# A change to a kernel

A Trainium2 kernel in raw Bass. Each change is traced through the code before it is run; then its result is given, and at the end why.

## The inputs

From the reference program:

~~~python
kernel_name = 'mk_hybrid_d1_jaxref_r8_73b810'
~~~

The reference program's inputs, by name, type and shape:

~~~text
L0_attn_a_x: float32 [8, 512, 128]
L0_attn_a_in_proj_w: float32 [4, 384, 128]
L0_attn_a_in_proj_b: float32 [4, 384]
L0_attn_a_out_proj_w: float32 [4, 128, 128]
L0_attn_a_out_proj_b: float32 [4, 128]
L0_attn_a_ffn1_w: float32 [4, 512, 128]
L0_attn_a_ffn1_b: float32 [4, 512]
L0_attn_a_ffn2_w: float32 [4, 128, 512]
L0_attn_a_ffn2_b: float32 [4, 128]
L0_attn_a_ln1_w: float32 [4, 128]
L0_attn_a_ln1_b: float32 [4, 128]
L0_attn_a_ln2_w: float32 [4, 128]
L0_attn_a_ln2_b: float32 [4, 128]
L0_attn_a_final_w: float32 [128]
L0_attn_a_final_b: float32 [128]
L0_attn_b_W_q: float32 [128, 128]
L0_attn_b_W_k: float32 [128, 128]
L0_attn_b_W_v: float32 [128, 128]
L0_attn_b_W_o: float32 [128, 128]
L0_ffn_centroids: float32 [8, 128]
L0_ffn_Wp: float32 [128, 128]
L0_ffn_bp: float32 [128]
L0_ffn_W1: float32 [8, 128, 512]
L0_ffn_b1: float32 [8, 512]
L0_ffn_W2: float32 [8, 512, 128]
L0_ffn_b2: float32 [8, 128]
~~~

## The kernel

This version passes the check below. Parts that the changes do not touch are left out, as marked.

~~~python
import math
from contextlib import ExitStack
import numpy as np
import concourse.bass as bass
from concourse import mybir
F32 = mybir.dt.float32
BF16 = mybir.dt.bfloat16
ALU = mybir.AluOpType
ACT = mybir.ActivationFunctionType
AX = mybir.AxisListType
P = 128
D = 128
T = 512
TT = T // P
# ... lines 15 to 24 left out
NPART = 3
ROW_ALIBI = NPART * NPART * HD
N_ALIBI = 12
ROW_MAX = 96
ROWS = ROW_MAX + NPART
LOADS = 2 * NPART
PAIRS = H // 2
QUADS = H // 4
CPP = 5
CHUNKS = PAIRS * CPP
CPQ = 2 * CPP
SUB = P // 4
SUBS = T // SUB
APQ = SUBS // 2 + 1
A_CHUNKS = QUADS * APQ
# ... lines 40 to 45 stand in the diff
MP_C, MP_WP, MP_BP, MP_B1, MP_N = 0, 8, 136, 137, 137 + 32
STREAMS = ((4, 4), (6, 2))
GROUPS = 2
TILE = 256
CAPS = tuple(n * T for streams in STREAMS for n in streams)
GTILES = tuple((2 * n + E * (TILE - 1)) // TILE for n in CAPS)
GROWS = tuple(E * n + (k - 2 * n // TILE) * TILE for n, k in zip(CAPS, GTILES))
GBASE = (0, GROWS[0], 0, GROWS[2])
LIST_ROWS = max(GROWS[0] + GROWS[1], GROWS[2] + GROWS[3])
FIRST = (GTILES[0], GTILES[2])
ETILES = GTILES[0] + GTILES[1]
assert ETILES == GTILES[2] + GTILES[3]
WN = 2 * FT * P + FT + D
# ... lines 59 to 66 stand in the diff
HEAD_LAG, HEAD_RATE = 8, 2.1
def _plain(eng):
    eng.get_value_cache().nocache = True
def hybrid_kernel(nc, x, apack, fpack, final, bpack, mpack, b2e, w1e, w2e,
                  alibi, rope, out, part_scr):
    ctx = ExitStack()
    with ctx:
        def sb(name, shape, dt=F32):
            return ctx.enter_context(nc.sbuf_tensor(name, shape, dt))
        def sem(name):
            return ctx.enter_context(nc.semaphore(name))
        xs = sb("xs", [P, JOBS * TT, D])
        ident = sb("ident", [P, P])
        ident_b = sb("ident_b", [P, P], BF16)
        mask_a = sb("mask_a", [P, P], BF16)
# ... lines 82 to 121 left out
        mx = sb("mx", [P, QUADS, APQ, SUBS])
# ... lines 123 to 149 left out
        before = sb("before", [P, E + 1, E])
# ... lines 151 to 207 left out
        a_ready = sem("a_ready")
        a_used = sem("a_used")
# ... lines 210 to 272 left out
                self.k += 1
                assert self.k <= self.each
                if wait:
                    self.eng.wait_ge(self.s, self.base + self.k)
            def end(self):
                assert self.k == self.each, (self.k, self.each)
        def tiles(buf, J):
            if isinstance(J, int):
                return buf[:, J * TT:(J + 1) * TT, :]
            return buf[:, bass.ds(J * TT, TT), :]
        def tile1(buf, J, t):
            if isinstance(J, int):
                return buf[:, J * TT + t, :]
            return buf[:, bass.ds(J * TT + t, 1), :].rearrange("p a d -> p (a d)")
        def a_parts(k):
# ... lines 288 to 296 stand in the diff
        def position(b, i, pos, jobs, job_a, job_b, extras):
            ja, ca = divmod((i + 1) * CHUNKS + pos + SKEW, CHUNKS)
            for what, rel, at in extras:
                if at == (pos, 0) and 0 <= i + rel < jobs:
                    what(b, i + rel)
            if 0 <= ja < jobs and job_a:
                job_a(b, ja, ca)
            if 0 <= i < jobs and job_b:
                job_b(b, i, pos)
            for what, rel, at in extras:
                if at == (pos, 1) and 0 <= i + rel < jobs:
                    what(b, i + rel)
        def order(encoder, rope, tile, finish):
            for n in range(-2 * CHUNKS, ENC * CHUNKS):
                encoder(n // CHUNKS, n % CHUNKS)
            tiles_order(0, lambda n: encoder(ENC + n // CHUNKS, n % CHUNKS), tile, finish,
                        lambda n: rope(-2 + n // CHUNKS, n % CHUNKS))
            for n in range(JOBS * CHUNKS):
                rope(n // CHUNKS, n % CHUNKS)
            tiles_order(1, lambda n: rope(JOBS + n // CHUNKS, n % CHUNKS), tile, finish, None)
        def tiles_order(round_, tail, tile, finish, head):
            p = 0
            for h in range(2 * FIRST[round_]):
                while p < min(2 * CHUNKS, TAIL_LEAD + TAIL_RATE[round_] * h):
# ... lines 321 to 332 left out
            while head and n < 2 * CHUNKS:
# ... lines 334 to 336 left out
        ENC = LAYERS * JOBS
        CLEARED = ENC + JOBS
        def ln_init(j):
            return [0, 2, 4, 5, 7, 8, 10, 11][j]
        def ln_index(b, j):
            if isinstance(b, int):
                if b == ENC:
                    return LN_B + j
                if j < 4:
                    return [1, 3, 6, 9][j]
            return b + j + JOBS
        LN_B = JOBS + ENC
        XT_B = ENC
        def slot_loads(round_, k):
            return round_ * len(range(k, ETILES, DEEP))
        def first_of_group(S):
            return S % JOBS in (0, STREAMS[S // JOBS][0])
        def last_of_group(S):
            return S % JOBS in (STREAMS[S // JOBS][0] - 1, JOBS - 1)
        def group(S):
            return GROUPS * (S // JOBS) + (S % JOBS >= STREAMS[S // JOBS][0])
        ROUTE = ENC - JOBS
        COMBINE_FROM, COMBINE_EVERY, COMBINE_BESIDE = (7, 12), (6, 6), (1, 4)
        GATHER_BESIDE = {1 + 6 * S + at: (S, k) for S in range(5) for k, at in enumerate((0, 1, 3, 4))}
        COMBINE = {1: (-2, 27), 2: (-1, 8), 3: (-1, 28), 4: (1, 15), 5: (2, 15), 6: (3, 15), 7: (4, 15)}
        GATHER = {1: (-2, 15, 1), 2: (-2, 36, 1), 3: (-1, 16, 1), 4: (0, 16, 5), 5: (1, 18, 5), 6: (2, 18, 5), 7: (3, 18, 5)}
        def spread(j):
            return ROUTE <= j < ENC - 2
# ... lines 365 to 371 stand in the diff
                          else 34 if n < 33 else 37), 1))
        def rope_at(n):
            at = 26 if n == 0 else 27 + n if n <= 28 else 30 + n
            return (-1 - at // CHUNKS, (at % CHUNKS, 1))
        def gather_buffer(S):
            return 0 if 4 <= S < JOBS else S % 2
        def gathers(S):
            return sum(gather_buffer(n) == gather_buffer(S) for n in range(S + 1))
        def beside(round_, i):
            return round_ == 0 and i >= FIRST[0]
        def one_bank(round_, i):
            return round_ == 0 and i >= FIRST[0] - 3
        def bank_of_results(round_, i):
            return bankY[0 if one_bank(round_, i) else (round_ * ETILES + i) % 2]
        @block.tensor
        def _(pe):
# ... lines 388 to 401 left out
            def route_transposes(S):
                pe.wait_ge(rxn_ready, S + 1)
                if S < JOBS:
                    i = ROUTE + S + 2
# ... lines 406 to 425 left out
            def route_ranks(S):
                pe.wait_ge(sel_ready, S + 1)
                if S < JOBS:
                    i = ROUTE + S + 3
                    pe.wait_ge(v_ready, min(i + 3, ENC))
                    pe.wait_ge(mT_ready, min(i + 1, ENC))
                    pe.wait_ge(gelu_done, FT * min(i - 1, ENC))
                else:
                    i = S - JOBS + 2
                    pe.wait_ge(v_ready, ENC + min(i + 3, JOBS))
                    pe.wait_ge(mT_ready, ENC + min(i + 1, JOBS))
                first = first_of_group(S)
                ranks = bankF[:, 0:TT * E].rearrange("p (t e) -> p t e", t=TT)
                mm(ranks, lower_b[:], sel_b[:], start=True, stop=False)
                for d in range(1, TT):
                    last = mm(ranks[:, d:TT, :], ones_b[:], sel_b[:, 0:TT - d, :], start=False,
                              stop=(first and d == TT - 1))
                if not first:
                    for t in range(TT):
                        last = mm(ranks[:, t, :], ones_b[:], selsum_b[:, (S - 1) % 2, :], start=False, stop=(t == TT - 1))
                if last_of_group(S):
                    last = mm(bankF[:, 64:64 + E], ones_b[:], selsum_b[:, S % 2, :], start=True, stop=True)
                last.then_inc(rank_made, 1)
            def attention(base, jobs, rope_job):
                def xt(b, j):
# ... lines 451 to 456 left out
                    transposes(xn_ready, ln_index(b, j), xt_ready)
                def project(b, j, k):
                    if k == 0:
                        pe.wait_ge(xnT_ready, b + j + 1)
                        if j % 4 == 0:
                            pe.wait_ge(apack_loaded, 4 * (b + j) + 16)
                    else:
                        pe.wait_ge(qk_ready, 2 * (b + j) + 1)
                    mm4(bankF[:], ap_sb[:, k * D:(k + 1) * D], xnT[:]).then_inc(proj_ready, 1)
                def project_rope(b, j, k):
                    if k == 0:
                        pe.wait_ge(xnT_ready, XT_B + j + 1)
                    else:
                        pe.wait_ge(rproj_used, ROPE_EACH * j + k)
                    mm4(bankF[:], bp_sb[:, k * D:(k + 1) * D], xnT[:]).then_inc(rproj_ready, 1)
                def project_v(b, j):
                    if rope_job:
                        pe.wait_ge(rproj_used, ROPE_EACH * (j + 1))
                        wv = bp_sb[:, 4 * D:5 * D]
                    else:
                        pe.wait_ge(qk_ready, 2 * (b + j) + 2)
                        wv = ap_sb[:, 2 * D:3 * D]
                    for t in range(TT):
# ... lines 480 to 486 stand in the diff
                        pe.wait_ge(stack_loaded[quad], LOADS * 16 * (b + j + 1))
                    if n == 0 and j == 0 and rope_job:
                        pe.wait_ge(ey_added, FIRST[0])
                    if b + j > 0 or n >= 3:
                        pe.wait_ge(a_used, A_CHUNKS * (b + j) + n - 2)
                    Q, K, bk = QS[j % 2], KS[j % 2], bankA[n % 3]
                    col, ends = 0, []
                    for i in a_parts(k):
                        w = (i + 1) * SUB
                        for h in range(4):
                            mm(bk[h * SUB:(h + 1) * SUB, col:col + w], Q[0:ROW_MAX, 4 * quad + h, i * SUB:(i + 1) * SUB],
                               K[0:ROW_MAX, 4 * quad + h, 0:w], start=(col == 0), stop=False)
                        col += w
                        ends.append(col // SUB - 1)
# ... lines 501 to 506 left out
                def pass_b(b, j, c):
                    pair, k = divmod(c, CPP)
# ... lines 509 to 512 left out
                    if j > 0 or c >= 2:
                        pe.wait_ge(exp_done, CHUNKS * (b + j) + c - 1)
                    Q, K, bk = QS[j % 2], KS[j % 2], bankB[c % 2]
                    for n, (h, col, t) in enumerate(B_CHUNKS[k]):
                        hh, w = 2 * pair + h, T - t * P
                        last = mm4(bk[:, col:col + w], K[0:ROWS, hh, t * P:(t + 1) * P], Q[0:ROWS, hh, t * P:T],
                                   start=(n == 0 or b + j < CLEARED), stop=(b + j < CLEARED))
                    if b + j >= CLEARED:
# ... lines 521 to 525 left out
                def pv(b, j, g, tiles_of_keys):
                    if tiles_of_keys[0] == 0:
                        if b + j < CLEARED:
                            pe.wait_ge(future_cleared, 4 * (QUADS * (b + j) + g) + 3)
                        else:
                            pe.wait_ge(exp_done, CHUNKS * (b + j) + CPQ * (g + 1))
                        if g == 0:
                            pe.wait_ge(v_ready, b + j + 1)
                        if j > 0 or g > 0:
                            pe.wait_ge(ot_done, QUADS * (b + j) + g)
                    if tiles_of_keys[-1] == TT - 1 and b + j < CLEARED:
                        pe.wait_ge(future_cleared, 4 * (QUADS * (b + j) + g + 1))
                    for kt in tiles_of_keys:
                        for h in range(4):
                            last = mm(bankPV[32 * h:32 * h + HD + 1, kt * P:T], V[(b + j) % 3][:, kt, 4 * g + h, :],
                                      Pq[g % 2][:, h, KT_COL[kt]:KT_COL[kt] + T - kt * P],
                                      start=(kt == 0), stop=(kt == TT - 1))
                    if kt == TT - 1:
                        last.then_inc(pv_done, 1)
                def ot_transposes(b, j, t):
                    if t == 0:
                        pe.wait_ge(ot_done, QUADS * (b + j + 1))
                        if rope_job and j > 0:
                            pe.wait_ge(route_step, COUNTED * (JOBS + j - 1) + 1)
                        if j > 0:
                            pe.wait_ge(x_added if rope_job else f_added, 2 * (b + j) - 1)
                    else:
                        pe.wait_ge(norm_done, TT * (b + j) + t)
                    for g in range(QUADS):
                        last = nc.tensor.transpose(bankR[:, g * P:(g + 1) * P], OT[:, g, t * P:(t + 1) * P], ident[:])
                    last.then_inc(otT_ready, 1)
                def attn_transposes(b, j):
# ... lines 558 to 561 left out
                def out_project(b, j):
# ... lines 563 to 569 left out
                def max_transposes(b, j):
# ... lines 571 to 582 left out
                def ffn_xt(b, j):
                    if j > ROUTE:
                        pe.wait_ge(route_step, COUNTED * (j - ROUTE - 1) + 1)
                    transposes(fxn_ready, b + j, fxt_ready)
                def ffn_up(b, j, ft):
                    if ft == 0:
                        pe.wait_ge(fxnT_ready, b + j + 1)
                    if ft >= 2:
                        pe.wait_ge(gelu_done, FT * (b + j) + ft - 1)
                    mm4(bankG[ft][:], fp_sb[:, FP_W1 + ft * P:FP_W1 + (ft + 1) * P], xnT[:]).then_inc(h_ready, 1)
                def ffn_down(b, j, t):
                    if t == 0:
                        pe.wait_ge(gelu_done, FT * (b + j + 1))
                    for ft in range(FT):
                        last = mm4(bankR[:, t * D:(t + 1) * D], fhT[:, ft, t * P:(t + 1) * P],
                                   fp_sb[:, FP_W2 + ft * D:FP_W2 + (ft + 1) * D],
# ... lines 599 to 637 stand in the diff
                return lambda i, pos: position(base, i, pos, jobs, pass_a, pass_b, extras)
            def rows_to_columns(round_, i):
                n = round_ * ETILES + i
                pe.wait_ge(w_loaded[i % DEEP], 2 * 16 * (slot_loads(round_, i % DEEP) + i // DEEP + 1))
                if i == 0:
                    jobs = ENC + round_ * JOBS
                    pe.wait_ge(a_used, A_CHUNKS * jobs)
                    pe.wait_ge(exp_done, CHUNKS * jobs)
                if n >= 1:
                    pe.wait_ge(exT_ready, n)
                for h in range(2):
                    last = nc.tensor.transpose(bankX[beside(round_, i)][:, h * P:(h + 1) * P], xrows[i % DEEP][:, h, :], ident[:])
                last.then_inc(ex_ready, 1)
            def up(round_, i):
                n = round_ * ETILES + i
# ... lines 653 to 693 left out
        def _(act):
# ... lines 695 to 703 left out
            def attention(base, jobs, rope_job):
                def xnt(b, j):
# ... lines 706 to 713 left out
                def evac_qk(b, j, k):
                    if k == 0 and j % 4 == 0:
                        A(bqs[:], ap_sb[:, AP_COL + 2:AP_COL + 3], ACT.Copy, scale=1.0 / math.sqrt(HD)).then_inc(bqs_ready, 4)
                        act.wait_ge(bqs_ready, b + j + 4)
                    act.wait_ge(proj_ready, 3 * (b + j) + k + 1)
                    if k == 0 and j >= 1:
                        act.wait_ge(p3_ready, 2 * (b + j))
                    if k == 0:
                        A(qk[:, 0, :], bankF[:], ACT.Identity, bias=bqs[:], scale=1.0 / math.sqrt(HD)).then_inc(qk_ready, 1)
                    else:
                        A(qk[:, 1, :], bankF[:], ACT.Identity,
                          bias=ap_sb[:, AP_COL + 3:AP_COL + 4]).then_inc(qk_ready, 1)
                def exps(b, j, c):
                    pair, k = divmod(c, CPP)
                    g = pair // 2
                    if c % CPQ == 0 and (j > 0 or g >= 2):
# ... lines 730 to 733 left out
                    act.wait_ge(b_ready, CHUNKS * (b + j) + c + 1)
                    bk = bankB[c % 2]
                    h0 = 2 * (pair % 2)
                    if k < 4:
                        dst = Pq[g % 2][:, h0 + k // 2, (k % 2) * T:(k % 2) * T + T]
                        src = bk[:]
                    else:
                        dst = Pq[g % 2][:, h0:h0 + 2, 2 * T:PCOLS]
                        src = bk[:].rearrange("p (h c) -> p h c", h=2)
                    A(dst, src, ACT.Exp).then_inc(exp_done, 1)
                def evac_ot(b, j, g):
                    act.wait_ge(pv_done, QUADS * (b + j) + g + 1)
                    if g == 0 and j > 0:
                        act.wait_ge(otT_ready, TT * (b + j))
                    A(OT[:, g, :], bankPV[:], ACT.Copy).then_inc(ot_done, 1)
# ... lines 749 to 761 stand in the diff
                      scale=fp_sb[:, FP_COL:FP_COL + 1]).then_inc(fxnT_ready, 1)
                def ffn_gelu(b, j):
                    if j >= 1:
                        act.wait_ge(y_ready, b + j)
                    for ft in range(FT):
                        act.wait_ge(h_ready, FT * (b + j) + ft + 1)
# ... lines 768 to 774 stand in the diff
                else:
                    route = ((route_columns, 18), (route_squares, 20))
                    extras += [(lambda b, j, what=what: what(j - ROUTE) if j >= ROUTE else None, -2, (pos, 1))
                               for what, pos in route]
                return lambda i, pos: position(base, i, pos, jobs, None, exps, extras)
            act.wait_ge(const_done, N_CONST)
            act.wait_ge(load_const, 16 * 3)
            def columns(round_, i):
                n = round_ * ETILES + i
                if i == 0:
                    act.wait_ge(pv_done, QUADS * (ENC + round_ * JOBS))
                act.wait_ge(ex_ready, n + 1)
                A(xcols[n % 2], bankX[beside(round_, i)][:, 0:TILE], ACT.Copy).then_inc(exT_ready, 1)
            def tile(round_, i, half_tile):
                n = round_ * ETILES + i
# ... lines 790 to 804 left out
        def _(dve):
# ... lines 806 to 992 left out
            def route_layernorm(S):
                M = S % JOBS
                if S < JOBS:
                    dve.wait_ge(f_added, 2 * (ROUTE + M + 1))
# ... lines 997 to 1018 left out
            def rope_ln():
                dve.wait_ge(combined, 1)
                ln_stats(ln_index(ENC, 0), 0)
                dve.wait_ge(xt_ready, XT_B)
                dve.wait_ge(fxt_ready, ENC)
                ln_apply(ln_index(ENC, 0), 0)
            def first_layernorms():
# ... lines 1026 to 1029 left out
                ln_stats(ln_index(0, 0), 0)
                ln_apply(ln_index(0, 0), 0)
            def attention(base, jobs, rope_job):
# ... lines 1033 to 1036 left out
                def lns(b, j):
                    if rope_job:
                        dve.wait_ge(combined, j + 1)
                    ln_stats(ln_index(b, j), stream(b, j))
                def lna(b, j):
# ... lines 1042 to 1045 left out
                    ln_apply(ln_index(b, j), stream(b, j))
                def first_ln(b, j, n):
                    k = 2 * j + n
                    if isinstance(b, int) and 0 < k < JOBS:
                        dve.wait_ge(x_loaded[1], 16)
                        ln_stats(ln_init(k), k)
                        ln_apply(ln_init(k), k, in_place=True)
                        dve.wait_ge(xn_ready, ln_init(k) + 1)
# ... lines 1054 to 1058 left out
                def split2(b, j, k):
                    dve.wait_ge(r1_ready, 2 * (b + j) + k + 1)
                    v.tensor_copy(parts[:, k, 1, :], resid[:, k, :]).then_inc(p2_ready, 1)
# ... lines 1062 to 1071 left out
                        v.tensor_tensor(rtmp[:, k, :], bankF[:], rope_sb[:, 2 * k + 1, :],
                                        ALU.mult).then_inc(rproj_used, 1)
                        dve.wait_ge(rproj_used, ROPE_EACH * j + n + 1)
                        v.tensor_tensor(qk[:, k, :], qk[:, k, :], rtmp[:, k, :], ALU.add).then_inc(qk_ready, 1)
                        split1(b, j, k)
                def take_v(b, j):
                    dve.wait_ge(proj_ready, (3 * ENC + j + 1) if rope_job else 3 * (b + j) + 3)
                    dst = V[(b + j) % 3][:, :, :, 0:HD]
                    src = bankF[:].rearrange("p (t h d) -> p t h d", t=TT, h=H)
                    if b + j >= 3:
                        dve.wait_ge(pv_done, QUADS * (b + j - 2))
                    if rope_job:
                        v.tensor_copy(dst, src).then_inc(v_ready, 1)
                    else:
                        bias = ap_sb[:, AP_BV:AP_BV + D].rearrange("p (h d) -> p h d", h=H)
# ... lines 1087 to 1093 stand in the diff
                    w = sum(i + 1 for i in a_parts(k))
                    src = bankA[n % 3][:, 0:w * SUB].rearrange("p (n c) -> p n c", c=SUB)
                    v.tensor_reduce(mx[:, quad, k, 0:w], src, axis=AX.X, op=ALU.max).then_inc(a_used, 1)
                def negate_split(b, j):
                    ch = Chain(dve, max_step, b + j, 4)
                    dve.wait_ge(a_used, A_CHUNKS * (b + j + 1))
                    for k in range(APQ):
                        lo = 0
                        for i in a_parts(k):
                            last = v.tensor_reduce(mneg[:, i, :], mx[:, :, k, lo:lo + i + 1], axis=AX.X, op=ALU.max, negate=True)
                            lo += i + 1
                    ch.link(last)
                    part = [mparts[:, :, a * QUADS:(a + 1) * QUADS] for a in range(NPART)]
                    if j >= 1:
                        dve.wait_ge(mT_made, b + j)
                    if b + j < CLEARED:
# ... lines 1110 to 1118 left out
                def evac_max(b, j):
# ... lines 1120 to 1124 left out
                def normalise(b, j, t):
                    dve.wait_ge(otT_ready, TT * (b + j) + t + 1)
                    heads = bankR[:].rearrange("p (h c) -> p h c", h=H)
                    ch = Chain(dve, norm_step, TT * (b + j) + t, 1)
                    ch.link(v.reciprocal(rl[:], heads[:, :, HD]))
                    ch.end()
                    if t == 0 and j > 0:
                        dve.wait_ge(attnT_made, b + j)
                    v.tensor_tensor(attn[:, t, :].rearrange("p (h d) -> p h d", h=H), heads[:, :, 0:HD],
                                    rl[:].unsqueeze(2).broadcast_to([P, H, HD]), ALU.mult).then_inc(norm_done, 1)
                def add_x(b, j):
# ... lines 1136 to 1145 left out
                def ffn_lns(b, j):
                    dve.wait_ge(x_added, 2 * (b + j + 1))
                    ln_stats(b + j, stream(b, j), fln_step)
                def ffn_lna(b, j):
                    ln_apply(b + j, stream(b, j), frstd_ready, fxn_ready)
                def ffn_add(b, j):
                    dve.wait_ge(y_ready, b + j + 1)
                    rows = tiles(xs, stream(b, j))
                    y = bankR[:].rearrange("p (t d) -> p t d", t=TT)
                    v.tensor_tensor(rows, rows, y, ALU.add).then_inc(f_added, 1)
                    dve.wait_ge(f_added, 2 * (b + j) + 1)
                    b2 = fp_sb[:, FP_B2:FP_B2 + D].unsqueeze(1).broadcast_to([P, TT, D])
                    v.tensor_tensor(rows, rows, b2, ALU.add).then_inc(f_added, 1)
                extras = []
                if rope_job:
                    extras += [(lambda b, j, n=n: rotate(b, j, n), 2, (4 + 2 * n, 1)) for n in range(4)]
                    extras += [(lambda b, j: split2(b, j, 0), 2, (11, 1)), (take_v, 2, (13, 1)),
# ... lines 1163 to 1176 stand in the diff
                    extras += [(lambda b, j, n=n: route(JOBS + j, n), *rope_at(n)) for n in range(STEPS)]
                    extras += [(lambda b, j, S=S, i=i: combine(S) if j == i + 2 else None, 2, (pos, 1))
                               for S, (i, pos) in COMBINE.items()]
                else:
                    extras += [(lambda b, j, n=n: route(j - ROUTE, n) if spread(j) else None, *spread_at(n)) for n in range(STEPS)]
                    extras += [(lambda b, j, what=what: what(j - ROUTE) if j >= ROUTE else None, -2, (pos, 1))
                               for what, pos in ((route_layernorm, 0), (final_apply, 3), (second_layernorm, 7), (route_apply, 15))]
                    extras += [(lambda b, j, n=n: route(j - ROUTE, n) if dense(j) else None, *dense_at(n)) for n in range(STEPS)]
                return lambda i, pos: position(base, i, pos, jobs, maxima, None, extras)
            def add_bias(round_, i):
                n = round_ * ETILES + i
                dve.wait_ge(ey_ready, n + 1)
                if n >= 3:
                    dve.wait_ge(y_stored[n % 3], 16 * (n // 3))
                v.tensor_tensor(yrows[n % 3], bank_of_results(round_, i)[:, 0:2 * D].rearrange("p (h d) -> p h d", h=2),
# ... lines 1192 to 1197 left out
            def finish(round_, q):
                S, at = divmod(q - COMBINE_FROM[round_], COMBINE_EVERY[round_])
                if at == 0 and 0 <= S < COMBINE_BESIDE[round_]:
# ... lines 1201 to 1235 left out
        def _(pool):
            g = nc.gpsimd
            def rsqrt(n, steps=ln_step, done=rstd_ready):
                pool.wait_ge(steps, 3 * n + 3)
                g.tensor_tensor(rstd[:], veps[:], mhalf[:], ALU.pow).then_inc(done, 1)
# ... lines 1241 to 1256 left out
            rsqrt(ln_init(0))
# ... lines 1258 to 1284 left out
            def first_ln(b, j, n):
                k = 2 * j + n
                if isinstance(b, int) and 0 < k < JOBS:
                    rsqrt(ln_init(k))
# ... lines 1289 to 1337 left out
            def attention(base, jobs, rope_job):
# ... lines 1339 to 1343 left out
                    n = 2 * (b + j) + k
                    pool.wait_ge(p2_ready, n + 1)
                    g.tensor_tensor(parts[:, k, 2, :], resid[:, k, :], parts[:, k, 1, :],
                                    ALU.subtract).then_inc(p3_ready, 1)
                def clear_future(b, j, pair):
                    pool.wait_ge(exp_done, CHUNKS * (b + j) + CPP * (pair + 1))
                    h0 = 2 * (pair % 2)
                    rows = Pq[(pair // 2) % 2][:, h0:h0 + 2, :]
                    for n, blocks in ((6, rows.rearrange("p h (n c) -> p (h n) c", c=T)[:, :, 0:P]),
                                      (2, rows[:, :, KT_COL[3]:KT_COL[3] + P])):
                        g.affine_select(out=blocks, in_=blocks, compare_op=ALU.is_ge, fill=0.0, base=0,
                                        pattern=[[0, n], [1, P]],
                                        channel_multiplier=-1).then_inc(future_cleared, 1)
                extras = []
                extras += [(lambda b, j, pair=pair: clear_future(b, j, pair), 0,
# ... lines 1359 to 1365 stand in the diff
                        init_stack(1)
# ... lines 1367 to 1373 stand in the diff
                             (lambda S: picked_root(S) if spread(ROUTE + S) else None, -3, 12))
                    for k in range(TT):
                        route += ((lambda S, k=k: scatter(S, (2 * k, 2 * k + 1)) if dense(ROUTE + S) else None, -2, 35 + k),)
                    for c, at in enumerate(SPREAD):
                        route += ((lambda S, c=c: scatter(S, (c,)) if spread(ROUTE + S) else None, -3, at),)
                    extras += [(lambda b, j, what=what: what(j - ROUTE) if j >= ROUTE else None, rel, (pos, 1))
                               for what, rel, pos in route]
                else:
                    route = ((lambda S: route_rsqrt(JOBS + S), -1, 20), (norm_root, -1, 26), (picked_root, -2, 15)) + tuple(
                        (lambda S, c=c: scatter(S, (c,)), -2, at) for c, at in enumerate(ROPE_SPREAD))
                    extras += [(lambda b, j, what=what: what(JOBS + j), rel, (pos, 1))
                               for what, rel, pos in route]
                    extras += [(lambda b, j, S=S, i=i, k=k: gather(S, k) if j == i + 2 else None, 2, (pos + each * k, 1))
                               for S, (i, pos, each) in GATHER.items() for k in range(TT)]
                return lambda i, pos: position(base, i, pos, jobs, None, None, extras)
            def tile(round_, i, half_tile):
                pass
            def finish(round_, q):
# ... lines 1392 to 1398 left out
                if round_ == 0 and q == COMBINE_FROM[0]:
                    rsqrt(ln_index(ENC, 0))
# ... lines 1401 to 1407 left out
            rsqrt(ln_index(0, 0))
# ... lines 1409 to 1416 left out
        def _(sp):
# ... lines 1418 to 1425 left out
            def attention(base, jobs, rope_job):
# ... lines 1427 to 1443 left out
                def load(b, j, q):
                    if q == 0:
                        sp.wait_ge(parts_stored, 32 * (b + j + 1))
                        if rope_job and j == 0:
                            sp.wait_ge(alibi_cleared, 32)
                        if isinstance(b, int) and b == 0 and j < 2:
                            sp.wait_ge(alibi_loaded[j], 32)
                    if j >= 2:
                        sp.wait_ge(b_ready, CHUNKS * (b + j - 2) + CPQ * (q + 1))
                    heads = slice(q * 4 * T, (q + 1) * 4 * T)
                    for n in range(NPART):
                        src = part_scr[j % 2, 0, n].rearrange("(d h) t -> d (h t)", d=HD)[:, heads]
                        sp.dma_start(QS[j % 2][n * 24:(n + 1) * 24, 4 * q:4 * q + 4, :],
                                     src.unsqueeze(0).broadcast_to([NPART, HD, 4 * T])).then_inc(stack_loaded[q], 16)
                        src = part_scr[j % 2, 1].rearrange("a (d h) t -> (a d) (h t)", d=HD)[:, heads]
                        sp.dma_start(KS[j % 2][n * 24:(n + 1) * 24, 4 * q:4 * q + 4, :],
                                     src).then_inc(stack_loaded[q], 16)
                def load_max(b, j):
                    sp.wait_ge(mT_ready, b + j + 1)
                    for s in range(TT):
# ... lines 1464 to 1470 stand in the diff
                        rows = e_pack.rearrange("e p f -> p e f")
                        for dst, src in ((rows[:, :, 0:FT * P], w1e.rearrange("p (e f) -> p e f", e=E)),
                                         (rows[:, :, FT * P:2 * FT * P], w2e.rearrange("p (e f) -> p e f", e=E)),
                                         (rows[:, :, 2 * FT * P:2 * FT * P + FT],
                                          mpack[:, MP_B1:MP_N].rearrange("p (e f) -> p e f", e=E)),
                                         (rows[:, :, WN - D:WN], b2e.unsqueeze(0).broadcast_to([P, E, D]))):
                            sp.dma_start(dst, src).then_inc(e_packed, 16)
                def residual(b, j):
                    if j >= ROUTE:
                        M = j - ROUTE
                        if M >= 1:
                            sp.wait_ge(rfin_step, 3 * M)
                        sp.dma_start(rtmp[:, 0, :].rearrange("p (t d) -> p t d", t=TT),
                                     xv[:, M * TT:(M + 1) * TT, :]).then_inc(xr_loaded, 16)
# ... lines 1485 to 1494 left out
                return lambda i, pos: position(base, i, pos, jobs, None, None, extras)
            def load_tile(round_, i):
                g, slot = int(i >= FIRST[round_]), i % DEEP
                at = i - g * FIRST[round_]
                if round_ == 0 and i == 0:
                    sp.wait_ge(e_packed, 64)
                if at == 0:
# ... lines 1502 to 1508 left out
                e = sp.value_load(table[g][0:1, 0, at:at + 1], min_val=0, max_val=E - 1)
                r = sp.value_load(table[g][0:1, 1, at:at + 1], min_val=0, max_val=LIST_ROWS - TILE)
# ... lines 1511 to 1539 left out
def kernel(**inputs):
# ... lines 1541 to 1574 left out
    pos = np.arange(T)
    hi, lo = (pos // 8 * 8).astype(f), (pos % 8).astype(f)
    alibi = np.zeros((3, N_ALIBI, H, T), f)
    for n, s in enumerate((s1, s2, s3)):
        for m, p in enumerate((hi, lo)):
# ... lines 1580 to 1582 left out
    at = np.minimum(pos, 255).astype(f)
    theta = (10000.0 ** (-2.0 * np.arange(HD // 2, dtype=f) / HD)).astype(f)
    ang = at[None, :] * theta[:, None]
    cos, sin = np.cos(ang).astype(f), np.sin(ang).astype(f)
    dim = np.repeat(np.arange(HD), H)
    C, S = cos[dim // 2], sin[dim // 2] * np.where(dim % 2 == 0, -1, 1)[:, None].astype(f)
# ... lines 1589 to 1600 left out
~~~

## The check

Each version is built for the chip and then run in the instruction-level simulator with its race detector on. The run must end, and the outputs must be finite and agree with the reference within bounds. A version can fail by a data race, a semaphore race, a deadlock, NaN or inf, wrong values, a read of memory that it has not written, or a refusal by the build. The simulator fills memory that was never written with NaN and refuses most reads of bytes that still belong to an earlier tile.

## Change 1, to the kernel above

~~~diff
--- before.py
+++ after.py
@@ -40,6 +40,7 @@
 HCOLS = 1536
 PCOLS = 1280
 SKEW = 2 * CPP
+WITHOUT = {False: (13, 14, 22, 38), True: (9, 19, 29, 39)}
 AP_QKV, AP_BV, AP_COL, AP_N = 0, 384, 512, 516
 FP_W1, FP_W2, FP_B2, FP_WO, FP_BO, FP_COL, FP_N = 0, 512, 1024, 1152, 1280, 1408, 1414
 BP_N = 6 * D
@@ -59,8 +60,8 @@
 DEEP = 6
 CLEAR = N_ALIBI * H * T // D
 CLEARS = -(-LIST_ROWS // CLEAR)
-TAIL_LEAD, TAIL_RATE = 5, (2.0, 1.5)
-SPREAD = (19, 20, 22, 24, 26, 28, 30, 32)
+TAIL_LEAD, TAIL_RATE = 6, (2.0, 1.5)
+SPREAD = (20, 21, 23, 25, 27, 29, 31, 33)
 ROPE_SPREAD = (23, 24, 26, 27, 29, 30, 32, 33)
 STEPS, COUNTED = 35, 33
 PICKED, RANKED = 28, 29
@@ -288,9 +289,11 @@
             if k == 0:
                 return [SUBS - 1]
             return [k - 1] if 2 * k == SUBS else [k - 1, SUBS - 1 - k]
-        def a_chunk(c):
-            quad, k = divmod(c, CPQ)
-            return (quad, k, APQ * quad + k) if k < APQ else (quad, None, None)
+        def a_chunk(c, rope_job):
+            if (c - SKEW) % CHUNKS in WITHOUT[rope_job]:
+                return None, None, None
+            n = c - sum((pos + SKEW) % CHUNKS < c for pos in WITHOUT[rope_job])
+            return (*divmod(n, APQ), n)
         B_CHUNKS = [[(0, 0, 0)], [(0, 0, 1), (0, 384, 3)], [(1, 0, 0)], [(1, 0, 1), (1, 384, 3)],
                     [(0, 0, 2), (1, 256, 2)]]
         KT_COL = [0, 512, 1024, 896]
@@ -365,7 +368,7 @@
         def dense(j):
             return j >= ENC - 2
         def spread_at(n):
-            at = 23 if n == 0 else 24 + n if n <= 28 else 26 + n
+            at = 23 if n == 0 else 24 + n if n <= 28 else 27 + n
             return (-2 - at // CHUNKS, (at % CHUNKS, 1))
         def dense_at(n):
             return (-2, ((23 if n == 0 else 25 if n < 7 else 26 if n < 14 else 27 if n < 20 else 28 if n < 29
@@ -480,7 +483,7 @@
                         last = mm4(bankF[:, t * D:(t + 1) * D], xnT[:, t * P:(t + 1) * P], wv)
                     last.then_inc(proj_ready, 1)
                 def pass_a(b, j, c):
-                    quad, k, n = a_chunk(c)
+                    quad, k, n = a_chunk(c, rope_job)
                     if k is None:
                         return
                     if k == 0:
@@ -599,39 +602,42 @@
                                    start=(ft == 0), stop=(ft == FT - 1))
                     if t == TT - 1:
                         last.then_inc(y_ready, 1)
-                extras = [(xt, 2, (0, 1))]
+                extras = [(xt, 2, (0 if rope_job else 1, 1))]
                 if rope_job:
                     extras += [(lambda b, j, k=k: project_rope(b, j, k), 2, (3 + 2 * k, 1)) for k in range(4)]
                     extras += [(project_v, 2, (12, 1))]
                 else:
-                    extras += [(lambda b, j, k=k: project(b, j, k), 2, (4 + 3 * k, 1)) for k in range(2)]
-                    extras += [(project_v, 2, (10, 1))]
+                    extras += [(lambda b, j, k=k: project(b, j, k), 2, (4 + 4 * k, 1)) for k in range(2)]
+                    extras += [(project_v, 2, (13, 1))]
                 def up_at(ft, pos):
                     return (lambda b, j: ffn_up(b, j, ft), -1, (pos, 1))
-                def quad_at(g, kts, pos):
-                    return (lambda b, j: pv(b, j, g, kts), 0, (pos, 1))
+                def down_at(t, pos):
+                    return (lambda b, j: ffn_down(b, j, t), -1, (pos, 1))
+                def quad_at(g, kts, rel, pos):
+                    return (lambda b, j: pv(b, j, g, kts), rel, (pos, 1))
+                KTS = ((0,), (1,), (2, 3))
+                if rope_job:
+                    quads = ((0, 0, (14, 18, 19)), (1, 0, (22, 23, 25)), (2, 0, (32, 33, 34)), (3, -1, (2, 3, 4)))
+                    sums = (7, 9, 11, 13)
+                else:
+                    quads = ((3, -1, (3, 5, 5)), (0, 0, (14, 19, 19)), (1, 0, (21, 29, 30)), (2, 0, (34, 38, 39)))
+                    sums = (7, 10, 12, 13)
+                for g, rel, at in quads:
+                    extras += [quad_at(g, kts, rel, pos) for kts, pos in zip(KTS, at)]
                 if not rope_job:
-                    extras += [up_at(0, 26), up_at(1, 27), quad_at(1, (0,), 29), quad_at(1, (1,), 29),
-                               up_at(2, 29), up_at(3, 29), quad_at(1, (2, 3), 29)]
-                    extras += [(lambda b, j, t=t: ffn_down(b, j, t), -1, (29, 1)) for t in range(TT)]
-                second = ((22, 1), (23, 1), (25, 1))
-                third = ((32, 1), (33, 1), (34, 1)) if rope_job else ((33, 1), (34, 1), (35, 1))
-                for g, rel, at in ((0, 0, ((14, 1), (18, 1), (19, 1))), (1, 0, second if rope_job else ()), (2, 0, third)):
-                    for kts, place in zip(((0,), (1,), (2, 3)), at):
-                        extras += [(lambda b, j, g=g, kts=kts: pv(b, j, g, kts), rel, place)]
-                for n, kts in enumerate(((0,), (1,), (2, 3))):
-                    extras += [(lambda b, j, kts=kts: pv(b, j, 3, kts) if b + j < CLEARED else None, -1, (2 + n, 1)),
-                               (lambda b, j, kts=kts: pv(b, j, 3, kts) if b + j >= CLEARED else None, -1, (1 + n, 1))]
-                extras += [(lambda b, j, t=t: ot_transposes(b, j, t), -1, (7 + 2 * t, 1)) for t in range(TT)]
-                extras += [(attn_transposes, -1, (15, 1)), (out_project, -1, (17, 1)), (max_transposes, 1, (31, 1))]
+                    extras += [up_at(0, 28), up_at(1, 28), up_at(2, 29), up_at(3, 29)]
+                    extras += [down_at(0, 30), down_at(1, 30), down_at(2, 32), down_at(3, 36)]
+                extras += [(lambda b, j, t=t: ot_transposes(b, j, t), -1, (pos, 1)) for t, pos in enumerate(sums)]
+                extras += [(attn_transposes, -1, (15 if rope_job else 16, 1)), (out_project, -1, (17 if rope_job else 18, 1)),
+                           (max_transposes, 1, (31 if rope_job else 33, 1))]
                 if not rope_job:
-                    extras += [(ffn_xt, -1, (24, 1))]
+                    extras += [(ffn_xt, -1, (25, 1))]
                 if rope_job:
                     route = ((route_transposes, -1, 22), (route_project, -1, 23), (route_dots, -1, 25), (route_ranks, -2, 18))
                     extras += [(lambda b, j, what=what: what(JOBS + j), rel, (pos, 1)) for what, rel, pos in route]
                 else:
                     route = ((route_transposes, 17), (route_project, 19), (route_dots, 22))
-                    extras += [(lambda b, j: route_ranks(j - ROUTE) if spread(j) else None, -3, (14, 1))]
+                    extras += [(lambda b, j: route_ranks(j - ROUTE) if spread(j) else None, -3, (15, 1))]
                     extras += [(lambda b, j, what=what: what(j - ROUTE) if j >= ROUTE else None, -2, (pos, 1))
                                for what, pos in route]
                     extras += [(lambda b, j: route_ranks(j - ROUTE) if dense(j) else None, -2, (33, 1))]
@@ -749,13 +755,12 @@
                 def evac_attn(b, j):
                     act.wait_ge(attnT_made, b + j + 1)
                     A(attnT[:], bankR[:], ACT.Copy).then_inc(attnT_ready, 1)
-                extras = [(xnt, 2, (1, 1))]
+                extras = [(xnt, 2, (1 if rope_job else 2, 1))]
                 if not rope_job:
-                    extras += [(lambda b, j, k=k: evac_qk(b, j, k), 2, (5 + 3 * k, 0)) for k in range(2)]
-                extras += [(lambda b, j: evac_ot(b, j, 3) if b + j >= CLEARED else None, -1, (4, 1)),
-                           (lambda b, j: evac_ot(b, j, 3) if b + j < CLEARED else None, -1, (5, 1))]
-                extras += [(lambda b, j, g=g, at=at: evac_ot(b, j, g), 0, (at, 1)) for g, at in enumerate((20, 26 if rope_job else 30, 35 if rope_job else 36))]
-                extras += [(evac_attn, -1, (15, 1))]
+                    extras += [(lambda b, j, k=k: evac_qk(b, j, k), 2, (5 + 4 * k, 0)) for k in range(2)]
+                for g, rel, pos in ((3, -1, 5), (0, 0, 20 if rope_job else 19), (1, 0, 26 if rope_job else 31), (2, 0, 35 if rope_job else 39)):
+                    extras += [(lambda b, j, g=g: evac_ot(b, j, g), rel, (pos, 1))]
+                extras += [(evac_attn, -1, (15 if rope_job else 16, 1))]
                 def ffn_x(b, j):
                     act.wait_ge(fxt_ready, b + j + 1)
                     A(xnT[:], bankF[:], ACT.Identity, bias=fp_sb[:, FP_COL + 1:FP_COL + 2],
@@ -768,7 +773,7 @@
                         A(fhT[:, ft, :], bankG[ft][:], ACT.Gelu,
                           bias=fp_sb[:, FP_COL + 2 + ft:FP_COL + 3 + ft]).then_inc(gelu_done, 1)
                 if not rope_job:
-                    extras += [(ffn_x, -1, (24, 1)), (ffn_gelu, -1, (27, 1))]
+                    extras += [(ffn_x, -1, (25, 1)), (ffn_gelu, -1, (27, 1))]
                 if rope_job:
                     route = ((route_columns, 22), (route_squares, 24))
                     extras += [(lambda b, j, what=what: what(JOBS + j), -1, (pos, 1)) for what, pos in route]
@@ -1087,7 +1092,7 @@
                         v.tensor_tensor(dst, src, bias.unsqueeze(1).broadcast_to([P, TT, H, HD]),
                                         ALU.add).then_inc(v_ready, 1)
                 def maxima(b, j, c):
-                    quad, k, n = a_chunk(c)
+                    quad, k, n = a_chunk(c, rope_job)
                     if k is None:
                         return
                     dve.wait_ge(a_ready, A_CHUNKS * (b + j) + n + 1)
@@ -1163,14 +1168,14 @@
                                (lambda b, j: split2(b, j, 1), 2, (15, 1))]
                 else:
                     extras += [(lambda b, j: split1(b, j, 0), 2, (6, 1)), (lambda b, j: split1(b, j, 1), 2, (9, 1)),
-                               (lambda b, j: split2(b, j, 0), 2, (9, 1)), (take_v, 2, (11, 1)),
+                               (lambda b, j: split2(b, j, 0), 2, (9, 1)), (take_v, 2, (13, 1)),
                                (lambda b, j: split2(b, j, 1), 2, (12, 1))]
-                extras += [(lambda b, j, t=t: normalise(b, j, t), -1, (8 + 2 * t, 0)) for t in range(TT)]
-                extras += [(add_x, -1, (18, 1)), (negate_split, 1, (28, 1)), (evac_max, 1, (31, 1)),
-                           (lns, 3, (33, 1)), (lna, 3, (36, 1))]
+                extras += [(lambda b, j, t=t: normalise(b, j, t), -1, (8 + 2 * t if rope_job or t < 3 else 13, 0)) for t in range(TT)]
+                extras += [(add_x, -1, (18, 1)), (negate_split, 1, (28, 1) if rope_job else (30, 0)), (evac_max, 1, (31 if rope_job else 34, 1)),
+                           (lns, 3, (33 if rope_job else 25, 1)), (lna, 3, (36 if rope_job else 26, 1))]
                 if not rope_job:
-                    extras += [(ffn_lns, -1, (19, 1)), (ffn_lna, -1, (21, 1)), (ffn_add, -1, (30, 1))]
-                    extras += [(lambda b, j, n=n: first_ln(b, j, n), 2, (17 + 8 * n, 1)) for n in range(2)]
+                    extras += [(ffn_lns, -1, (19, 1)), (ffn_lna, -1, (21, 1)), (ffn_add, -1, (36, 1))]
+                    extras += [(lambda b, j, n=n: first_ln(b, j, n), 2, (17 + 6 * n, 1)) for n in range(2)]
                 if rope_job:
                     extras += [(lambda b, j, what=what: what(JOBS + j), -1, (pos, 1))
                                for what, pos in ((route_layernorm, 19), (route_apply, 21))]
@@ -1359,7 +1364,7 @@
                             (CPP * (pair + 1) - 1, 1)) for pair in range(PAIRS)]
                 extras += [(lambda b, j: split(b, j, 0), 2, (5, 1)), (lambda b, j: split(b, j, 1), 2, (8, 1)),
                           (lambda b, j: split3(b, j, 0), 2, (10, 1)), (lambda b, j: split3(b, j, 1), 2, (13, 1)),
-                          (lambda b, j: rsqrt(ln_index(b, j)), 3, (34, 1))]
+                          (lambda b, j: rsqrt(ln_index(b, j)), 3, (34 if rope_job else 26, 1))]
                 def second_stack(b, j):
                     if isinstance(b, int) and b + j == 0:
                         pool.wait_ge(p3_ready, 2)
@@ -1367,7 +1372,7 @@
                 if not rope_job:
                     extras += [(second_stack, 2, (14, 1))]
                     extras += [(lambda b, j: rsqrt(b + j, fln_step, frstd_ready), -1, (20, 1))]
-                    extras += [(lambda b, j, n=n: first_ln(b, j, n), 2, (17 + 8 * n, 1)) for n in range(2)]
+                    extras += [(lambda b, j, n=n: first_ln(b, j, n), 2, (17 + 6 * n, 1)) for n in range(2)]
                     route = ((lambda S: route_rsqrt(2 * S), -2, 1), (final_bias, -1, 33), (final_rows, -2, 4),
                              (lambda S: route_rsqrt(2 * S + 1), -2, 8), (norm_root, -2, 24),
                              (lambda S: picked_root(S) if dense(ROUTE + S) else None, -2, 32),
@@ -1464,7 +1469,7 @@
                         sp.dma_start(QS[j % 2][ROW_MAX:ROW_MAX + NPART, :, s * P:(s + 1) * P],
                                      mT[s * SUB:s * SUB + NPART * QUADS, :]).then_inc(m_loaded, 16)
                 extras = [(store, 2, (14, 1)), (lambda b, j: load(b, j, 0), 2, (15, 1)),
-                          (lambda b, j: load(b, j, 1), 2, (20, 1)), (load_max, 1, (33 if rope_job else 32, 1)),
+                          (lambda b, j: load(b, j, 1), 2, (20, 1)), (load_max, 1, (33 if rope_job else 35, 1)),
                           (lambda b, j: load(b, j, 2), 2, (36, 1)), (lambda b, j: load(b, j, 3), 2, (39, 1))]
                 def pack_experts(b, j):
                     if j == 1:
~~~

### Trace

1. Hunks in diff order:
 - `WITHOUT`, `TAIL_LEAD` 5→6, `SPREAD` one later, and `a_chunk(c, rope_job)`: indices into `bankA`, `mx`, `a_ready`, `a_used`.
 - `spread_at`: route steps from 29 on run one position later.
 - PE placements: `xt`, `project`, `project_v`, `pv`, `ffn_up`, `ffn_down`, `ot_transposes`, `attn_transposes`, `out_project`, `max_transposes`, `ffn_xt`, `route_ranks` (`bankF`, `bankR`, `bankPV`, `bankG`).
 - ACT placements: `xnt`, `evac_qk`, `evac_ot`, `evac_attn`, `ffn_x`.
 - DVE placements: `take_v`, `normalise`, `negate_split`, `evac_max`, `lns`, `lna`, `ffn_add`, `first_ln`.
 - Pool `rsqrt` and `first_ln`; SP `load_max` 32→35.
 No new tile, operand or semaphore appears.

2. Does the new mapping produce every A chunk once? With `CHUNKS` 40 and `SKEW` 10, the encoder positions 13, 14, 22, 38 are c = 23, 24, 32, 8. So c 0..7 gives n 0..7, c 9..22 gives 8..21, c 25..31 gives 22..28, and c 33..39 gives 29..35. That is 36 = 4·9, and `divmod(n, APQ)` is quad and k. For rope the omitted c are 9, 19, 29, 39, the old mapping. PE and DVE call the same function, and 36 is divisible by three, so `bankA[n % 3]` stays aligned across jobs.

3. Can `mx` be overwritten before `negate_split` reads it? Encoder c=39 now runs at position 29, and c=0 of the next job at position 30. The new place `(30, 0)` lies before job A at 30 in `position`. It waits `a_used >= A_CHUNKS * (b + j + 1)`, and `ch.link(last)` follows the reads. The slot fits.

4. Are stack rows loaded when each quad begins? Quads start at n = 0, 9, 18, 27, which are c = 0, 10, 19, 30: positions 30, 0, 9, 20. Loads are issued at 15, 20, 36, 39 of the iteration in which quad 0 begins, and `stack_loaded[quad]` is waited when k is 0.

5. Could the PV quads deadlock with the exponentials? Quad 0 ends at PE 19; ACT `evac_ot` at (19,1) meets it, and PE 20 needs only exponentials through 18. Quad 1 opens at 21, needing `ot_done` from ACT 19 and Pool's pair 3 at 19. It ends at 30. ACT's chunk 30 reuses `Pq[1]`; PE reaches the end of quad 1 after `pass_b` 30, which needs exponentials only through 28. Quad 2 runs 34, 38, 39, and `evac_ot` is at 39. Quad 3 runs 3, 5, 5 of the next iteration with ACT at 5, before chunk 10 reuses its buffer. No cycle.

6. FFN: ACT `ffn_gelu` at 27 waits for `up` at PE 28. `pass_b` 28 needs exponentials through 26, and `pass_b` 29 needs chunk 27, issued on ACT before the gelu. `up` 2 and 3 at 29 wait gelu counts 1 and 2, both reachable. Chunk 28 follows all four gelus, and PE 30 needs it after `up` 3. `ffn_down` follows at 30, 30, 32, 36, and DVE `ffn_add` at 36 waits `y_ready`. The definition of `bankG` is left out. The earlier order already issued `up` 3 with quad 1 open in `bankPV`, so an alternating pair there would not include `bankPV`.

7. Normalisation: DVE (10,0) waits for `ot_transposes` at PE (10,1). PE job A there is c=20, n=19, needing `a_used` 17, while DVE has finished n=18. At 12, n=21 needs 19, and n=20 is done. At 13, PE has no A chunk; `project_v` and then the transpose run without DVE work from 13. `ot_transposes` t=1..3 wait `norm_done`, so `bankR` is not overwritten early.

8. V path: `evac_qk` (9,0) follows `project` at 8. Pool's split at 8 can wait for DVE at 9, while DVE's `split2(0)` at 9 needs only Pool's position 5. `take_v` at 13 waits `pv_done` for the job three earlier, whose quad 3 ends at PE 5. `xt`, `project`, `project_v` and route work keep their `bankF` order; spread `route_ranks` at 15 waits `v_ready` made at 13, and step 29 is now 56-40 = 16.

9. Moving `lna` from 36 to 26 puts it before `evac_max` at 34, so `xn_ready` no longer implies that `bankF` was evacuated. Could `xt` at (1,1) overwrite the maxima? Lines 451-456 are left out. A further chain exists: `load_max` waits `mT_ready`, and B chunks at position 0 use the loaded maximum rows. The wait on `m_loaded` itself is in left-out lines 509-512, in the region before `exp_done`. At iteration -1 there is no earlier maximum job. Nothing printed exposes a race.

10. Layernorm order: `first_ln` now runs at 17 and 23, `lns` at 25, `lna` at 26. Iteration -2 gives indices 2, 3; iteration -1 gives 4, 5, 6; iteration 0 gives 7, 8, 9; iteration 1 gives 10, 11, 12, matching `ln_init` and `ln_index`. Pool uses 17, 23, 26 in the same order. The FFN layernorm finishes at DVE 21 before `lns` 25 reuses shared scratch, and `ffn_xt` at 25 precedes `lna` at 26. For `j > ROUTE` it waits for DVE step 0 at 23, which is reachable.

11. `out_project` moves behind `route_transposes` at 17. The latter waits `rxn_ready` from DVE 15, so PE passes before DVE `add_x` at 18. Lines 406-425 hold any wait on the rank reads; step 29 is at 16 and 30 at 17, both before `add_x`. Spread step 34 lands at 21, before the next job's step 0 at 23, and scatters end at 33, before the dense ones at 35.

12. Tail: ACT `columns` at i=0 waits `pv_done` for all encoder jobs, produced by quad 3 at PE 5. `TAIL_LEAD` 6 issues positions 0 to 5 before the first half tile, so the wait can be met; five would have left it behind. `load_max` at 35 follows `evac_max` at 34.

13. No fault follows from the printed lines. The riskiest access is `xt` into `bankF` after the earlier `lna`. The `mT_ready` wait in `load_max`, followed by the B pass at position 0, is what appears to order it, with the PE side in left-out lines. The forecast is a pass; the residual risk is a hidden bank wait.

Verdict before the run: it passes the check (chance of passing: 82 in 100).

### Result

The version passed the check. It also gave the right result on a Trainium2 chip.

## Why change 1 passed

A near version failed with a data race:

~~~text
RaceCondition: Single-core race (core 0)
READ(mx) without proper synchronization with prior op WRITE(mx) which is DVE instruction #158, but this READ is only synchronized with DVE instructions through #157.
Prior Instruction I-47317 : DVE TensorReduce wait:S[a_ready]>=37 out=[dt.float32@mx_set:[[576, 128], [1, 16]]] in=[dt.float32@bank0_set:[[512, 128], [32, 16], [1, 32]]] op=AluOpType.max axis=AxisListType.X  update:S[a_used]++1
Current Instruction I-47319 : DVE TensorReduce wait:S[a_used]>=36 out=[dt.float32@mneg_set+60:[[64, 128], [1, 4]]] in=[dt.float32@mx_set:[[576, 128], [144, 4], [1, 16]]] op=AluOpType.max axis=AxisListType.X negate=True 
~~~

From that version to this one:

~~~diff
--- before.py
+++ after.py
@@ -61,5 +61,5 @@
 CLEAR = N_ALIBI * H * T // D
 CLEARS = -(-LIST_ROWS // CLEAR)
-TAIL_LEAD, TAIL_RATE = 5, (2.0, 1.5)
+TAIL_LEAD, TAIL_RATE = 6, (2.0, 1.5)
 SPREAD = (20, 21, 23, 25, 27, 29, 31, 33)
 ROPE_SPREAD = (23, 24, 26, 27, 29, 30, 32, 33)
@@ -1172,5 +1172,5 @@
                                (lambda b, j: split2(b, j, 1), 2, (12, 1))]
                 extras += [(lambda b, j, t=t: normalise(b, j, t), -1, (8 + 2 * t if rope_job or t < 3 else 13, 0)) for t in range(TT)]
-                extras += [(add_x, -1, (18, 1)), (negate_split, 1, (28 if rope_job else 30, 1)), (evac_max, 1, (31 if rope_job else 34, 1)),
+                extras += [(add_x, -1, (18, 1)), (negate_split, 1, (28, 1) if rope_job else (30, 0)), (evac_max, 1, (31 if rope_job else 34, 1)),
                            (lns, 3, (33 if rope_job else 25, 1)), (lna, 3, (36 if rope_job else 26, 1))]
                 if not rope_job:
~~~

The tight place is `mx`, which has one copy for all jobs. `ca` is `(pos + 10) % 40`, so the new encoder list puts a job's last maxima (c = 39, n = 35) at position 29. The next job's c = 0 comes at position 30. `negate_split` must fall between them.

At `(30, 0)`, `position` calls it before `job_a`. Its wait `a_used >= A_CHUNKS * (b + j + 1)` then covers every earlier write of `mx`, and `ch.link(last)` follows the last read.

The near version had `(28 if rope_job else 30, 1)`, which runs after `job_a`. The message shows the result. I-47317 waits `a_ready>=37`, so it is job 1, n = 0, and writes 16 values of `mx` at quad 0, k = 0. I-47319, job 0's first reduce, has out `mneg_set+60` (i = 15, as 60 = 4·15) and reads those 16 values, in each of four quads. It waits `a_used>=36`, which job 0 alone satisfies, so the 37th write is uncovered.

A larger wait would have ordered the pair, but the read would still find job 1's maxima there. The effect on the output was not run.

The rule is in the message, and the Trainium skill's VectorE page agrees: the drain between two Vector instructions does not make a read after a write safe without a semaphore.

The trace in hindsight. Step 3 decided it: "c=39 now runs at position 29, and c=0 of the next job at position 30" and `(30, 0)` precedes job A, which is exactly the pair in the near version's message. Step 2's count (8 + 14 + 7 + 7 = 36) supports it.

Step 13 names `xt` into `bankF` as the riskiest access; the near run shows the `mx` slot was the tighter one. Steps 6 (`bankG`), 9 and part of 11 rested on left-out lines, and step 8 relies on Pool's split, whose waits are partly left out. The pass settles those doubts for the simulator, and the chip gave the right result.

To carry over. When a schedule change moves the last producer or the next job's first producer of a single-copy buffer, place the consumer by the caller's order within a position (before or after the job), and check that its cumulative wait counts every write issued before it.
